# A change to a kernel

A Trainium2 kernel in raw Bass. Each change is traced through the code before it is run; then its result is given, and at the end why.

## The inputs

From the reference program:

~~~python
kernel_name = 'mk_gnn_resnorm_d2_gnn_r8_d2e7c8'
~~~

The reference program's inputs, by name, type and shape:

~~~text
x: float32 [6250, 64]
src: int32 [206250]
dst: int32 [206250]
edge_attr_64: float32 [206250, 64]
L0_gnn_W_l1: float32 [64, 128]
L0_gnn_b_l1: float32 [128]
L0_gnn_W_r1: float32 [64, 128]
L0_gnn_W_l2: float32 [128, 128]
L0_gnn_b_l2: float32 [128]
L0_gnn_W_r2: float32 [128, 128]
L0_gnn_W_out: float32 [128, 64]
L0_gnn_b_out: float32 [64]
L1_gnn_u: float32 [256, 64]
L1_gnn_W1a: float32 [128, 64]
L1_gnn_b1a: float32 [64]
L1_gnn_W1b: float32 [64, 64]
L1_gnn_b1b: float32 [64]
L1_gnn_W2a: float32 [192, 64]
L1_gnn_b2a: float32 [64]
L1_gnn_W2b: float32 [64, 64]
L1_gnn_b2b: float32 [64]
~~~

## The kernel

This version passes the check below. Parts that the changes do not touch are left out, as marked.

~~~python
from contextlib import ExitStack
import math
import concourse.bass as bass
from concourse import mybir
F32 = mybir.dt.float32
BF16 = mybir.dt.bfloat16
FP16 = mybir.dt.float16
I32 = mybir.dt.int32
I16 = mybir.dt.int16
ALU = mybir.AluOpType
ACT = mybir.ActivationFunctionType
AX_X = mybir.AxisListType.X
P = 128
N = 6250
E = 206250
F = 64
H = 128
EPS = 1e-5
ALPHA = 1.6732632423543772848170429916717
SCALE = 1.0507009873554804934193349852946
LN_ALPHA = math.log(ALPHA)
# ... lines 22 to 32 stand in the diff
SB_GROUPS = 56
SBN = SB_GROUPS * GROUP
NSB = 14
PAIRS = NSB // 2
# ... lines 37 to 44 stand in the diff
EJ = EG // P
NEG = -(-E // EG)
# ... lines 47 to 51 left out
GN = 250
GE = 1250
# ... lines 54 to 59 stand in the diff
        return nc.dram_tensor(name, shape, dt, kind="Internal").ap()
    table = dram("edge_table", [TROWS, 2 * ROW], F32)
    firsts_d = dram("first_dst", [P, RPP], I16)
    coarse_d = dram("coarse_dst", [P], I16)
    A_d = dram("counts_matrix", [NSB, P, SRC_BLOCKS * SBN], FP16)
    hp_d = dram("h1_parts", [3, NPAD, H], BF16)
    h1_d = dram("h1_rows", [NPAD, H], F32)
    p_d = dram("source_terms", [NPAD, F], F32)
    with ExitStack() as ctx:
        def sb(name, shape, dt):
            return ctx.enter_context(nc.sbuf_tensor(name, shape, dt))
        def sem(name):
            return ctx.enter_context(nc.semaphore(name))
# ... lines 73 to 116 stand in the diff
        agg3S = sb("agg3S", [F + 1, 2, SBN], F32)
        xm = sb("xm", [CH, 2, NCH, F], F32)
        xTs = sb("xTs", [P, SBN], F32)
        Wl1s = sb("Wl1s", [P, H], F32)
        Wr1s = sb("Wr1s", [F + 1, H], F32)
# ... lines 122 to 128 left out
        hs = sb("hs", [CH, NCH, H], F32)
        ht = sb("ht", [CH, NCH, H], F32)
        hv = sb("hv", [CH, NCH, H], F32)
        hpart = sb("hpart", [CH, 3, NCH, H], BF16)
# ... lines 133 to 155 left out
        dst_i = over(4 * EPP, EPP, I32)
        lane_i = over(8 * EPP, EPP, I32)
        blk_i = over(12 * EPP, EPP, I32)
        grp_i = over(16 * EPP, EPP, I32)
        comb = over(24 * EPP, 2 * EPP, F32).rearrange("p (r c) -> p r c", c=2 * ROW)
        code_a = over(32 * EPP, EPP, F32)
# ... lines 162 to 166 left out
        at = [0]
# ... lines 168 to 195 left out
        hr = iota_i[0:CH, :].bitcast(F32).rearrange("p (c f) -> p c f", f=H)
# ... lines 197 to 203 left out
        cnt_ps = [bank(f"cnt_ps{i}", [P, 512]) for i in range(2)]
        agg_ps = bank("agg_ps", [P, 512])
        agg3_ps = bank("agg3_ps", [P, 512])
        u_ps = bank("u_ps", [P, 512])
        v_ps = bank("v_ps", [P, 512])
        t_ps = bank("t_ps", [P, 512])
        t2_ps = bank("t2_ps", [P, 512])
        pads_set = sem("pads_set")
        dst_in, src_in, x_in, w_in, w2_in = sem("dst_in"), sem("src_in"), sem("x_in"), sem("w_in"), sem("w2_in")
        iota_set = sem("iota_set")
        consts = sem("consts")
        firsts_made, firsts_out, firsts_in = sem("firsts_made"), sem("firsts_out"), sem("firsts_in")
        table_made, table_out = sem("table_made"), sem("table_out")
        x1_made = sem("x1_made")
        dve0 = sem("dve0")
# ... lines 219 to 227 stand in the diff
        agg_ready, agg_moved = sem("agg_ready"), sem("agg_moved")
        A_stored = [sem("A_stored0"), sem("A_stored1")]
        xm_in = [sem("xm_in0"), sem("xm_in1")]
        xT_ready, xT_moved, uv_ready, layer_dve, h_ready, h_split, h_stored = (sem(n) for n in (
            "xT_ready", "xT_moved", "uv_ready", "layer_dve", "h_ready", "h_split", "h_stored"))
        sp_at, pool_at, act_at, pe_at, dve_at = sem("sp_at"), sem("pool_at"), sem("act_at"), sem("pe_at"), sem("dve_at")
        pool_dep, idx_made, zm_made = sem("pool_dep"), sem("idx_made"), sem("zm_made")
        part_in, parts_in = [sem(f"part_in{i}") for i in range(3)], sem("parts_in")
# ... lines 236 to 267 left out
        def Asb(half):
            return A_sb[:, half, :].rearrange("p (b n) -> p b n", n=SBN)
        def by_node(t, m):
            return t[bass.ds(m * SBN, SBN), :].rearrange("(c q) f -> q c f", q=CH)
# ... lines 272 to 292 left out
        def _(sp):
# ... lines 294 to 316 left out
            for to, frm in ((Wl2s, Wl2), (Wr2s, Wr2), (Wouts, Wout), (bl2s, bl2.partition_broadcast(CH)),
# ... lines 318 to 322 left out
                sp.dma_start(to if isinstance(to, bass.AP) else to[:, :], frm).then_inc(w2_in, 16)
# ... lines 324 to 326 left out
            def store_h(m, half):
                sp.wait_ge(h_split, m + 1)
# ... lines 329 to 352 stand in the diff
                sp.dma_start(rows[0:LREST, LCH, :], x[LAST + LCH * CH:N, :]).then_inc(done, 16)
            last_rows(xm[:, 1], xm_in[1])
            def load_parts(parts, blocks, done):
                for part in parts:
                    sp.dma_start(Hsb[:, part, blocks, :], hp_d[part, blocks.start * P:blocks.stop * P, :].rearrange("(b p) f -> p b f", p=P)).then_inc(done, 16)
            early, late = slice(0, EARLY), slice(EARLY, SRC_BLOCKS)
            sp.wait_ge(hot_ready, NSB * SB_GROUPS)
            sp.wait_ge(h_stored, 64 * (NSB - 2))
# ... lines 361 to 368 left out
            def load_hx(m, half):
                at = NSB - 2 if isinstance(m, int) and m == 0 else m - 2
# ... lines 371 to 376 left out
            def superblock2(s, half, at_before=None):
# ... lines 378 to 381 left out
                if isinstance(s, int) and s == 1:
                    sp.dma_start(h1m[1][:, :, :], by_node(h1_d, NSB - 1)).then_inc(hx_in[1], 16)
                    last_rows(xm[:, 1], hx_in[1])
                else:
                    load_hx(s, half)
                sp.wait_ge(p_ready, s)
                sp.dma_start(by_node(p_d, s - 3 if at_before is None else at_before), pc[:, :, :]).then_inc(p_stored, 16)
# ... lines 389 to 396 stand in the diff
                sp.dma_start(to[:, 0:gE, :], frm[0:gE * EG].rearrange("(g p j) -> p g j", p=P, j=EJ)).then_inc(edges_in, 16)
                sp.dma_start(to[0:ETAIL // EJ, gE, :], frm[gE * EG:gE * EG + ETAIL // EJ * EJ].rearrange("(p j) -> p j", j=EJ)).then_inc(edges_in, 16)
# ... lines 399 to 402 left out
            with sp.Fori(1, PAIRS - 1) as j:
# ... lines 404 to 488 left out
        def _(pool):
# ... lines 490 to 493 left out
            pool.iota(iota_i[:, :], [[1, 512]], 0, 0).then_inc(iota_set, 1)
            pool.memset(ident[:, :], 0.0).then_inc(iota_set, 1)
            pool.memset(zrow[:, :], 0.0).then_inc(iota_set, 1)
            pool.memset(X3[:, :, F:F + 1], 1.0).then_inc(iota_set, 1)
            pool.memset(cnt_sel[:, :], 0.0).then_inc(iota_set, 1)
            pool.wait_ge(iota_set, 5)
            pool.affine_select(out=ident[:, :], in_=ident[:, :], compare_op=ALU.not_equal, fill=1.0,
# ... lines 501 to 508 stand in the diff
            pool.memset(ones_r[:, :], 1.0).then_inc(ones_set, 1)
# ... lines 510 to 566 stand in the diff
            with pool.Fori(2, NSB) as m:
                pool.wait_ge(x2_ready, m + 3)
                pool.sem_inc(pool_at, 1)
# ... lines 570 to 590 left out
            def gather(g, k):
                for j in range(EJ):
                    pool.indirect_dma_start(
                        out=gath[k][:, j * F:(j + 1) * F], out_offset=None, in_=p_d,
                        in_offset=bass.IndirectOffsetOnAxis(ap=src_cur[k][:, j:j + 1], axis=0)).then_inc(gath_in[k], 16)
# ... lines 596 to 610 left out
            with pool.If_ne(pool.to_reg(left), 0):
                edges_end(pool)
                pool.memset(acc[:, :], 0.0).then_inc(ge_zero, 1)
                def general_gather(g):
                    pool.wait_ge(ge_idx, g + 1)
                    pool.sem_inc(pool_at, 1)
                    for j in range(EJ):
                        pool.indirect_dma_start(
                            out=gath[0][:, j * F:(j + 1) * F], out_offset=None, in_=p_d,
                            in_offset=bass.IndirectOffsetOnAxis(ap=src_cur[0][:, j:j + 1], axis=0)).then_inc(ge_rows, 16)
                with pool.Fori(0, NEG - 1) as g:
# ... lines 622 to 625 left out
                pool.wait_ge(ge_added, NEG + 1)
# ... lines 627 to 681 stand in the diff
                act.wait_ge(hT_turned, m + 1)
                act.activation(hTs[:, :], t_ps[:, 0:SBN], ACT.Copy).then_inc(hT_moved, 1)
                act.wait_ge(h2_turned, m + 1)
                act.activation(h2T, t2_ps[:, 0:SBN], ACT.Copy).then_inc(h2_moved, 1)
                act.wait_ge(var_ready, m + 1)
                act.activation(st[:, 3, :], st[:, 2, :], ACT.Sqrt, bias=eps_t[0:CH, 0:1], scale=1.0 / F).then_inc(std_ready, 1)
# ... lines 688 to 792 left out
            for i, a in enumerate(HALVES4):
                act.wait_ge(var4, i + 1)
                act.activation(st4[:, 2, a], st4[:, 1, a], ACT.Sqrt, bias=eps_t[0:CH, 0:1], scale=1.0 / F).then_inc(std4, 1)
        @block.tensor
        def _(pe):
# ... lines 798 to 818 stand in the diff
                    pe.wait_ge(xm_in[half], 16 * (m // 2 + 1) + (16 if m == NSB - 1 else 0))
                else:
                    pe.wait_ge(xm_in[half], (m - half) * 8 + 16)
                if not isinstance(m, int) or m > 0:
                    pe.wait_ge(h_ready, m)
                pe.sem_inc(pe_at, 1)
# ... lines 825 to 882 stand in the diff
            pe.wait_ge(h_ready, NSB)
            pe.wait_ge(chk_made, 1)
            pe.matmul(t2_ps[0:1, 0:1], chk[0:CH, 0:1], ones_c[0:CH, :], start=True, stop=True, skip_group_check=True).then_inc(chk_sum, 1)
            pe.transpose(t_ps[0:F, 0:F], W1bs[:, :], ident[0:F, 0:F])
            pe.matmul(v_ps[0:F, 0:1], W1bs[:, :], shift_b[:, 0:1], start=True, stop=True, skip_group_check=True).then_inc(wt_turned, 1)
# ... lines 888 to 969 left out
            for b in range(BODIES):
                layer2(NSB - 1, b, 1)
            left = pe.value_load(flag_i[0:1, 0:1], min_val=0, max_val=1)
            with pe.If_ne(pe.to_reg(left), 0):
# ... lines 974 to 980 stand in the diff
                general_ends(pe)
            pe.wait_ge(base_made, 1)
            pe.matmul(t2_ps[:, 0:NEG], ones_r[:, :], base_f[:, :], start=True, stop=True).then_inc(bases_ready, 1)
            pe.wait_ge(chkB_made, 3)
            pe.matmul(t2_ps[0:1, 0:1], chk[:, 7:8], ones_c[:, :], start=True, stop=True).then_inc(chkB_sum, 1)
            zb, sbk = [cnt_ps[0], cnt_ps[1], agg_ps], [agg3_ps, u_ps, v_ps]
# ... lines 987 to 1087 left out
        def _(dve):
            n0 = [0]
            def step(ins):
                n0[0] += 1
                ins.then_inc(dve0, 1)
                dve.wait_ge(dve0, n0[0])
            dve.sem_inc(x2_ready, 2)
# ... lines 1095 to 1142 stand in the diff
                return ap.unsqueeze(2).to_broadcast([CH, NCH, f])
            def every(ap, f):
                return ap.unsqueeze(1).to_broadcast([CH, NCH, f])
            def layer(m, at=None):
                general = at is not None
                at = m if at is None else at
                i = [0]
                def link(ins):
                    i[0] += 1
                    ins.then_inc(layer_dve, 1)
                    dve.wait_ge(layer_dve, m * 4 + i[0])
                dve.wait_ge(uv_ready, m + 1)
                link(dve.tensor_scalar(ctmp[:, :], t_ps[0:CH, SBN:SBN + NCH], 1.0, None, ALU.max))
# ... lines 1156 to 1174 stand in the diff
            step(dve.tensor_tensor(xr, x3, X12[:, :, 0:F], ALU.subtract))
            step(dve.tensor_copy(X12[:, :, F:2 * F], xr))
            step(dve.tensor_tensor(xr, xr, X12[:, :, F:2 * F], ALU.subtract))
# ... lines 1178 to 1194 stand in the diff
            def inverses(i):
                dve.tensor_scalar(inv[:, :, :], cnt_all[:, :, :], 1.0, None, ALU.max).then_inc(inv_made, 1)
# ... lines 1197 to 1221 left out
            def layer2(m, half, at=None):
                i = [0]
                at = m if at is None else at
# ... lines 1225 to 1311 left out
            def make_hot(g, k):
                if not isinstance(g, int) or g >= RING:
                    dve.wait_ge(seg_ready, g - RING + 1)
                dve.tensor_tensor(hot[k % RING], iota_w[:, :].unsqueeze(1).to_broadcast([P, EJ, WIN]),
                                  drel[:, bass.ds(g, 1), :].rearrange("p a j -> p (a j)").unsqueeze(2).to_broadcast([P, EJ, WIN]),
                                  ALU.is_equal).then_inc(hot_made, 1)
            def make_message(g, k):
                dve.wait_ge(selu_act, g * 2 + 2)
                e3, r3 = (b[k % 2].rearrange("p (j f) -> p j f", f=F) for b in (ex, rl))
# ... lines 1321 to 1433 left out
~~~

## The check

Each version is built for the chip and then run in the instruction-level simulator with its race detector on. The run must end, and the outputs must be finite and agree with the reference within bounds. A version can fail by a data race, a semaphore race, a deadlock, NaN or inf, wrong values, a read of memory that it has not written, or a refusal by the build. The simulator fills memory that was never written with NaN and refuses most reads of bytes that still belong to an earlier tile.

## Change 1, to the kernel above

~~~diff
--- before.py
+++ after.py
@@ -22,11 +22,12 @@
 SRC_BLOCKS = -(-N // P)
 EARLY = 42
 GROUP = 8
-CODES = SRC_BLOCKS * GROUP
-CHUNKS = 3
-ROW = 32
-WROWS = CHUNKS * P // ROW
-EPP = 51 * ROW
+PAIR = 2
+SUB = GROUP // PAIR
+CODES = SRC_BLOCKS * PAIR
+ROW = 16
+WROWS = P // ROW
+EPP = 102 * ROW
 TROWS = P * EPP // ROW
 RPP = EPP // ROW
 NO_NODE = 20000
@@ -37,8 +38,12 @@
 BODIES = 7
 BG = SB_GROUPS // BODIES
 BH = SRC_BLOCKS // BODIES
-SLOTS = 8
+SLOTS = 16
+AT_ONCE = 4
 CH = 112
+SETS = 2
+NSETS = NSB * SETS
+SBW = SB_GROUPS * SUB
 NCH = SBN // CH
 NPAD = NSB * SBN
 EG = 1024
@@ -54,6 +59,7 @@
 assert N % GN == 0 and E % GE == 0
 assert EARLY * P == (NSB - 2) * SBN
 assert NPAD >= N and SRC_BLOCKS == BODIES * BH and NCH * CH == SBN
+assert SETS * CH == SBW and SB_GROUPS % SLOTS == SLOTS // 2
 def build(nc, x, src, dst, edge_attr, Wl1, bl1, Wr1, Wl2, bl2, Wr2, Wout, bout,
           u, W1a, b1a, W1b, b1b, W2a, b2a, W2b, b2b, out):
     def dram(name, shape, dt):
@@ -73,44 +79,44 @@
         def bank(name, shape, dt=F32):
             return ctx.enter_context(nc.psum_tensor(name, shape, dt))
         A_sb = sb("A_sb", [P, 2, SRC_BLOCKS * SBN], FP16)
-        wT = CHUNKS * 8 * P // 2
+        wT = NSB * SBW // 2
         ar1 = sb("arena1", [P, 3 * SRC_BLOCKS * H // 2 + 2 * NCH * H + NCH * F], F32)
         w1 = SRC_BLOCKS * 2 * F // 2
         w2 = w1 + SRC_BLOCKS * (F + 2) // 2
         X12 = ar1[:, 0:w1].bitcast(BF16).rearrange("p (b f) -> p b f", f=2 * F)
         X3 = ar1[:, w1:w2].bitcast(BF16).rearrange("p (b f) -> p b f", f=F + 2)[:, :, 0:F + 1]
-        laneT = ar1[:, w2:w2 + wT].bitcast(FP16).rearrange("p (g k) -> p g k", k=CHUNKS)
-        codeT = ar1[:, w2 + wT:w2 + 2 * wT].bitcast(FP16).rearrange("p (g k) -> p g k", k=CHUNKS)
+        laneT = ar1[:, w2:w2 + wT].bitcast(FP16)
+        codeT = ar1[:, w2 + wT:w2 + 2 * wT].bitcast(FP16)
         Hsb = ar1[:, 0:3 * SRC_BLOCKS * H // 2].bitcast(BF16).rearrange("p (a b f) -> p a b f", a=3, f=H)
-        wl = SLOTS * CHUNKS * P // 2
-        wc = wl + SLOTS * CHUNKS * CODES // 2
+        wl = SLOTS * SUB * P // 2
+        wc = wl + SLOTS * SUB * CODES // 2
         ar2 = sb("arena2", [P, max(wc + P // 4, 2 * NSB * NCH * F)], F32)
-        lane_hot = ar2[:, 0:wl].bitcast(FP16).rearrange("p (s n c) -> p s n c", s=SLOTS, c=CHUNKS)
-        code_hot = ar2[:, wl:wc].bitcast(FP16).rearrange("p (s n c) -> p s n c", s=SLOTS, c=CHUNKS)
+        lane_hot = ar2[:, 0:wl].bitcast(FP16).rearrange("p (s n c) -> p s n c", n=P, c=2)
+        code_hot = ar2[:, wl:wc].bitcast(FP16).rearrange("p (s n c) -> p s n c", n=CODES, c=2)
         junk = ar2[:, wc:wc + P // 4].bitcast(mybir.dt.uint8)
         x2all = ar2[0:CH, 0:NSB * NCH * F].rearrange("p (m c f) -> p m c f", c=NCH, f=F)
         q2all = ar2[0:CH, NSB * NCH * F:2 * NSB * NCH * F].rearrange("p (m c f) -> p m c f", c=NCH, f=F)
-        wf = P // 2 + 4 * RPP
-        ww = wf + WROWS * 2 * ROW
-        wr = ww + 2 * WROWS * ROW
+        wf = P // 2 + NSETS * RPP // 2
+        ww = wf + SETS * WROWS * 2 * ROW
+        wr = ww + 2 * SETS * P
         ar3 = sb("arena3", [P, max(wr, 2 * NEG * EJ)], F32)
-        win = ar3[:, wf:ww].rearrange("p (r c) -> p r c", c=2 * ROW)
-        rel = ar3[:, ww:wr].rearrange("p (a n) -> p a n", a=2)
         coarse = ar3[:, 0:P // 2].bitcast(I16)
-        fine = ar3[:, P // 2:P // 2 + 4 * RPP].bitcast(I16).rearrange("p (n r) -> p n r", n=8)
+        fine = ar3[:, P // 2:wf].bitcast(I16).rearrange("p (n r) -> p n r", n=NSETS)
+        win = ar3[0:CH, wf:ww].rearrange("p (i r c) -> p i r c", i=SETS, c=2 * ROW)
+        rel = ar3[0:CH, ww:wr].rearrange("p (a i n) -> p a i n", a=2, i=SETS)
         src_e = ar3[:, 0:NEG * EJ].bitcast(I32).rearrange("p (g j) -> p g j", j=EJ)
         dst_e = ar3[:, NEG * EJ:2 * NEG * EJ].bitcast(I32).rearrange("p (g j) -> p g j", j=EJ)
         drel = ar3[:, NEG * EJ:2 * NEG * EJ].rearrange("p (g j) -> p g j", j=EJ)
-        rows12 = sb("rows12", [P, 1, WROWS], I32)
-        below = sb("below", [P, 8], F32)
-        part_of = sb("part_of", [P, 8], I32)
-        part_row = sb("part_row", [P, 8], F32)
-        start = sb("start", [P, 8], F32)
-        iota_code = sb("iota_code", [P, CODES, CHUNKS], FP16)
+        rows = sb("rows", [CH, SETS, WROWS], I32)
+        below = sb("below", [CH, NSETS], F32)
+        part_of = sb("part_of", [CH, NSETS], I32)
+        part_row = sb("part_row", [CH, NSETS], F32)
+        start = sb("start", [CH, NSETS], F32)
+        iota_code = sb("iota_code", [P, P, 2], FP16)
         iota_i = sb("iota_i", [P, 512], I32)
         iota_w = sb("iota_w", [P, WIN], F32)
-        thr = sb("thr", [P, 8], F32)
-        code0 = sb("code0", [P, 8], F32)
+        thr = sb("thr", [CH, NSETS], F32)
+        code0 = sb("code0", [CH, NSETS], F32)
         ident = sb("ident", [P, P], F32)
         zrow = sb("zrow", [P, 512], BF16)
         aggS = sb("aggS", [P, 2, SBN], F32)
@@ -219,9 +225,10 @@
         rows_ready, win_in, rel_ready, win_turned, win_moved = (sem(n) for n in (
             "rows_ready", "win_in", "rel_ready", "win_turned", "win_moved"))
         lane_made, lane_moved = sem("lane_made"), sem("lane_moved")
-        parts_found, fine_in = sem("parts_found"), sem("fine_in")
+        parts_found, coarse_found = sem("parts_found"), sem("coarse_found")
+        fine_in = [sem("fine_in0"), sem("fine_in1")]
         win_dve = sem("win_dve")
-        x_ones, relu_made = sem("x_ones"), sem("relu_made")
+        x_ones, relu_made, h_relu = sem("x_ones"), sem("relu_made"), sem("h_relu")
         hot_ready = sem("hot_ready")
         groups_summed = sem("groups_summed")
         counts_moved = sem("counts_moved")
@@ -329,24 +336,20 @@
                 sp.dma_start(by_node(h1_d, m), hs[:, :, :]).then_inc(h_stored, 16)
                 for part in range(3):
                     sp.dma_start(by_node(hp_d[part], m), hpart[:, part, :, :]).then_inc(h_stored, 16)
-            def superblock(s, half, layer):
-                if layer:
-                    if not isinstance(s, int):
-                        sp.wait_ge(xT_ready, s - 3)
-                    sp.dma_start(xm[:, half, :, :], by_node(x, s - 2)).then_inc(xm_in[half], 16)
+            def superblock(s, half):
+                if not isinstance(s, int) or s >= 1:
+                    if not isinstance(s, int) or s >= 3:
+                        sp.wait_ge(xT_ready, s - 2)
+                    sp.dma_start(xm[:, 1 - half, :, :], by_node(x, s - 1)).then_inc(xm_in[1 - half], 16)
                 sp.wait_ge(counts_moved, (s + 1) * SB_GROUPS + 2)
                 sp.dma_start(A_d[bass.ds(s, 1), :, :].rearrange("a p n -> (a p) n"), A_sb[:, half, :]).then_inc(A_stored[half], 16)
-                if layer:
+                if not isinstance(s, int) or s >= 2:
                     store_h(s - 2, half)
-            superblock(0, 0, False)
-            superblock(1, 1, False)
-            superblock(2, 0, True)
-            superblock(3, 1, True)
+            for s in range(4):
+                superblock(s, s % 2)
             with sp.Fori(2, PAIRS) as pair:
-                superblock(pair * 2, 0, True)
-                superblock(pair * 2 + 1, 1, True)
-            sp.wait_ge(xT_ready, NSB - 3)
-            sp.dma_start(xm[:, 0, :, :], by_node(x, NSB - 2)).then_inc(xm_in[0], 16)
+                superblock(pair * 2, 0)
+                superblock(pair * 2 + 1, 1)
             sp.wait_ge(xT_ready, NSB - 2)
             def last_rows(rows, done):
                 sp.dma_start(rows[:, 0:LCH, :], x[LAST:LAST + LCH * CH, :].rearrange("(c q) f -> q c f", q=CH)).then_inc(done, 16)
@@ -389,8 +392,8 @@
             superblock2(1, 1, NSB - 2)
             superblock2(2, 0, NSB - 1)
             sp.wait_ge(firsts_in, 16)
-            sp.wait_ge(rows_ready, PAIRS + 1)
-            sp.wait_ge(win_turned, PAIRS + 1)
+            sp.wait_ge(rows_ready, NSB)
+            sp.wait_ge(win_turned, NSB)
             sp.wait_ge(pads_set, 6)
             gE = NEG - 1
             for to, frm in ((src_e, src), (dst_e, dst)):
@@ -501,8 +504,8 @@
                                base=0, pattern=[[-1, P]], channel_multiplier=1).then_inc(iota_set, 1)
             pool.affine_select(out=cnt_sel[:, :], in_=cnt_sel[:, :], compare_op=ALU.not_equal, fill=1.0,
                                base=-F, pattern=[[0, 1]], channel_multiplier=1).then_inc(iota_set, 1)
-            pool.iota(thr[:, :], [[GROUP * P, 8]], 0, GROUP, allow_small_or_imprecise_dtypes=True).then_inc(iota_set, 1)
-            pool.iota(code0[:, :], [[P, 8]], 0, 1, allow_small_or_imprecise_dtypes=True).then_inc(iota_set, 1)
+            pool.iota(thr[:, :], [[PAIR * CH, NSETS]], 0, PAIR, allow_small_or_imprecise_dtypes=True).then_inc(iota_set, 1)
+            pool.iota(code0[:, :], [[CH, NSETS]], 0, 1, allow_small_or_imprecise_dtypes=True).then_inc(iota_set, 1)
             pool.memset(shift_b[:, :], -SCALE * ALPHA).then_inc(ones_set, 1)
             pool.memset(ln_alpha[:, :], LN_ALPHA).then_inc(ones_set, 1)
             pool.memset(eps_t[:, :], EPS).then_inc(ones_set, 1)
@@ -510,57 +513,60 @@
             pool.memset(ones_c[:, :], 1.0).then_inc(ones_set, 1)
             pool.wait_ge(firsts_out, 32)
             pool.wait_ge(parts_found, 1)
-            for n in range(8):
-                pool.indirect_dma_start(
-                    out=fine[:, n, :], out_offset=None, in_=firsts_d,
-                    in_offset=bass.IndirectOffsetOnAxis(ap=part_of[:, n:n + 1], axis=0)).then_inc(fine_in, 16)
+            def gather_fine(first, end, done):
+                for n in range(first, end):
+                    pool.indirect_dma_start(
+                        out=fine[0:CH, n, :], out_offset=None, in_=firsts_d,
+                        in_offset=bass.IndirectOffsetOnAxis(ap=part_of[:, n:n + 1], axis=0)).then_inc(done, 16)
+            def gather_windows(m):
+                pool.wait_ge(rows_ready, m + 1)
+                if not isinstance(m, int) or m > 0:
+                    pool.wait_ge(rel_ready, m * (SETS + 1))
+                pool.sem_inc(pool_at, 1)
+                for i in range(SETS):
+                    for j in range(WROWS):
+                        pool.indirect_dma_start(
+                            out=win[:, i, j, :], out_offset=None, in_=table,
+                            in_offset=bass.IndirectOffsetOnAxis(ap=rows[:, i, j:j + 1], axis=0)).then_inc(win_in, 16)
+            def split_h(m):
+                pool.wait_ge(h_relu, m + 1)
+                if not isinstance(m, int) or m > 0:
+                    pool.wait_ge(h_stored, m * 64)
+                pool.sem_inc(pool_at, 1)
+                pool.tensor_copy(hpart[:, 0], hs[:, :, :]).then_inc(pool_dep, 1)
+                pool.wait_ge(pool_dep, m * 4 + 1)
+                pool.sem_inc(pool_at, 1)
+                pool.tensor_tensor(hr[:, :, :], hs[:, :, :], hpart[:, 0], ALU.subtract).then_inc(pool_dep, 1)
+                pool.wait_ge(pool_dep, m * 4 + 2)
+                pool.sem_inc(pool_at, 1)
+                pool.tensor_copy(hpart[:, 1], hr[:, :, :]).then_inc(pool_dep, 1)
+                pool.wait_ge(pool_dep, m * 4 + 3)
+                pool.sem_inc(pool_at, 1)
+                pool.tensor_tensor(hr[:, :, :], hr[:, :, :], hpart[:, 1], ALU.subtract).then_inc(pool_dep, 1)
+                pool.wait_ge(pool_dep, m * 4 + 4)
+                pool.sem_inc(pool_at, 1)
+                pool.tensor_copy(hpart[:, 2], hr[:, :, :]).then_inc(h_split, 1)
+            gather_fine(0, 2 * SETS, fine_in[0])
             pool.wait_ge(table_out, 16)
-            def gather_windows(n):
-                pool.wait_ge(rows_ready, n + 1)
-                pool.sem_inc(pool_at, 1)
-                for j in range(WROWS):
-                    pool.indirect_dma_start(
-                        out=win[:, j, :], out_offset=None, in_=table,
-                        in_offset=bass.IndirectOffsetOnAxis(ap=rows12[:, 0, j:j + 1], axis=0)).then_inc(win_in, 16)
-            def split_h(m):
-                pool.wait_ge(h_ready, m + 1)
-                pool.wait_ge(h_stored, m * 64)
-                pool.sem_inc(pool_at, 1)
-                seq = [lambda: pool.tensor_scalar(hs[:, :, :], hs[:, :, :], 0.0, None, ALU.max),
-                       lambda: pool.tensor_copy(hpart[:, 0], hs[:, :, :]),
-                       lambda: pool.tensor_tensor(hr[:, :, :], hs[:, :, :], hpart[:, 0], ALU.subtract),
-                       lambda: pool.tensor_copy(hpart[:, 1], hr[:, :, :]),
-                       lambda: pool.tensor_tensor(hr[:, :, :], hr[:, :, :], hpart[:, 1], ALU.subtract),
-                       lambda: pool.tensor_copy(hpart[:, 2], hr[:, :, :])]
-                for i, op in enumerate(seq):
-                    if i < 5:
-                        op().then_inc(pool_dep, 1)
-                        pool.wait_ge(pool_dep, m * 5 + (i + 1))
-                        pool.sem_inc(pool_at, 1)
-                    else:
-                        op().then_inc(h_split, 1)
             gather_windows(0)
-            pool.wait_ge(win_turned, 1)
+            gather_fine(2 * SETS, NSETS, fine_in[1])
             gather_windows(1)
-            pool.wait_ge(win_turned, 2)
             gather_windows(2)
+            gather_windows(3)
+            gather_windows(4)
             split_h(0)
-            split_h(1)
-            with pool.Fori(2, PAIRS) as pair:
-                pool.wait_ge(win_turned, pair + 1)
-                pool.sem_inc(pool_at, 1)
-                gather_windows(pair + 1)
-                split_h(pair * 2 - 2)
-                split_h(pair * 2 - 1)
-            pool.wait_ge(rows_ready, PAIRS + 1)
-            pool.wait_ge(win_turned, PAIRS + 1)
+            with pool.Fori(3, NSB - 2) as m:
+                gather_windows(m + 2)
+                split_h(m - 2)
+            pool.wait_ge(rows_ready, NSB)
+            pool.wait_ge(win_turned, NSB)
             pool.memset(src_e[:, NEG - 1, :], 0).then_inc(pads_set, 1)
             pool.memset(dst_e[:, NEG - 1, :], NO_NODE).then_inc(pads_set, 1)
-            split_h(NSB - 2)
-            split_h(NSB - 1)
+            for m in range(NSB - 4, NSB):
+                split_h(m)
             pool.wait_ge(hot_ready, NSB * SB_GROUPS)
             pool.wait_ge(groups_summed, NSB * SB_GROUPS + SLOTS)
-            pool.wait_ge(win_turned, PAIRS + 1)
+            pool.wait_ge(win_turned, NSB)
             for m in range(2):
                 pool.wait_ge(x2_ready, m + 3)
                 pool.tensor_copy(x2all[:, NSB - 2 + m, :, :], x2c[:, :, :]).then_inc(x2_kept, 1)
@@ -627,55 +633,66 @@
         @block.scalar
         def _(act):
             act.wait_ge(iota_set, 9)
-            act.activation(iota_code[:, :, :], iota_i[:, 0:CODES].unsqueeze(2).to_broadcast([P, CODES, CHUNKS]), ACT.Copy, bias=1.0).then_inc(consts, 1)
+            act.activation(iota_code[:, :, :], iota_i[:, 0:P].unsqueeze(2).to_broadcast([P, P, 2]), ACT.Copy, bias=1.0).then_inc(consts, 1)
             act.activation(iota_w[:, :], iota_i[:, 0:WIN], ACT.Copy).then_inc(consts, 1)
             act.wait_ge(lane_made, 1)
             act.activation(comb[:, :, 0:ROW], lane_i.rearrange("p (r c) -> p r c", c=ROW), ACT.Copy).then_inc(lane_moved, 1)
             act.wait_ge(x_in, 32)
             act.activation(X12[:, :, 0:F], x_rows.rearrange("p (b f) -> p b f", f=F), ACT.Copy).then_inc(x1_made, 1)
-            def move_windows(n):
-                act.wait_ge(win_turned, n + 1)
+            def move_windows(m):
+                act.wait_ge(win_turned, m + 1)
                 act.sem_inc(act_at, 1)
-                cols = bass.ds(n * P, P)
-                act.activation(laneT[:, cols, :], t_ps[:, 0:CHUNKS * P].rearrange("p (k g) -> p g k", g=P), ACT.Copy).then_inc(win_moved, 1)
-                act.activation(codeT[:, cols, :], t2_ps[:, 0:CHUNKS * P].rearrange("p (k g) -> p g k", g=P), ACT.Relu).then_inc(win_moved, 1)
+                act.activation(laneT[:, bass.ds(m * SBW, SBW)], t2_ps[:, 0:SBW], ACT.Copy).then_inc(win_moved, 1)
+                act.activation(codeT[:, bass.ds(m * SBW, SBW)], t2_ps[:, SBW:2 * SBW], ACT.Relu).then_inc(win_moved, 1)
             def move_xT(m):
                 act.wait_ge(xT_ready, m + 1)
                 act.activation(xTs[0:F, :], t_ps[0:F, 0:SBN], ACT.Copy).then_inc(xT_moved, 1)
+            def relu_h(m):
+                act.wait_ge(h_ready, m + 1)
+                if not isinstance(m, int) or m > 0:
+                    act.wait_ge(h_stored, m * 64)
+                act.sem_inc(act_at, 1)
+                act.activation(hs[:, :, :], hv[:, :, :], ACT.Relu).then_inc(h_relu, 1)
             def move_agg(s, half):
                 act.wait_ge(agg_ready, s + 1)
                 act.activation(aggS[:, half, :], agg_ps[:, 0:SBN], ACT.Copy).then_inc(agg_moved, 1)
                 act.activation(agg3S[:, half, :], agg3_ps[0:F + 1, 0:SBN], ACT.Copy).then_inc(agg_moved, 1)
-            def superblock(s, half, mult=True, layer=True):
+            def move_counts(s, half, first, end):
                 dest = Asb(half)
-                with act.Fori(0, BODIES) as b:
+                with act.Fori(first, end) as b:
                     for k in range(BG):
                         act.wait_ge(groups_summed, (s * BODIES + b) * BG + (k + 1 + SLOTS))
                         act.sem_inc(act_at, 1)
-                        act.activation(dest[:, :, bass.ds((b * BG + k) * GROUP, GROUP)],
-                                       cnt_ps[k % 2][:, 0:CODES].rearrange("p (b j) -> p b j", j=GROUP),
+                        act.activation(dest[:, :, bass.ds((b * BG + k) * GROUP, GROUP)].rearrange("p b (w j) -> p b w j", j=PAIR),
+                                       cnt_ps[k % 2][:, 0:SUB * CODES].rearrange("p (w b j) -> p b w j", w=SUB, j=PAIR),
                                        ACT.Copy).then_inc(counts_moved, 1)
-                if mult:
+            def superblock(s, half):
+                known = isinstance(s, int)
+                if not known or s >= 2:
+                    act.wait_ge(A_stored[half], s // 2 * 16 if known else (s - half) * 8)
+                    move_xT(s - 2)
+                move_counts(s, half, 0, 3)
+                if not known or s < NSB - 1:
+                    move_windows(s + 1)
+                if not known or s >= 2:
+                    relu_h(s - 2)
+                move_counts(s, half, 3, BODIES)
+                if not known or s >= 1:
                     move_agg(s - 1, 1 - half)
-                if layer:
-                    move_xT(s - 2)
             move_windows(0)
-            superblock(0, 0, False, False)
-            move_windows(1)
-            superblock(1, 1, True, False)
-            def pair_of(pair):
-                act.wait_ge(A_stored[0], pair * 16)
-                act.sem_inc(act_at, 1)
+            for s in range(3):
+                superblock(s, s % 2)
+            superblock(3, 1)
+            with act.Fori(2, PAIRS - 1) as pair:
                 superblock(pair * 2, 0)
-                move_windows(pair + 1)
-                act.wait_ge(A_stored[1], pair * 16)
-                act.sem_inc(act_at, 1)
                 superblock(pair * 2 + 1, 1)
-            with act.Fori(1, PAIRS) as pair:
-                pair_of(pair)
+            superblock(NSB - 2, 0)
+            superblock(NSB - 1, 1)
             move_xT(NSB - 2)
+            relu_h(NSB - 2)
             move_agg(NSB - 1, 1)
             move_xT(NSB - 1)
+            relu_h(NSB - 1)
             act.wait_ge(wt_turned, 1)
             act.activation(WbT[:, 0:F], t_ps[0:F, 0:F], ACT.Copy, scale=SCALE).then_inc(wt_moved, 1)
             def layer2(m, s=None):
@@ -798,21 +815,16 @@
             pe.sem_inc(groups_summed, SLOTS)
             pe.sem_inc(counts_moved, 2)
             pe.wait_ge(iota_set, 9)
-            def turn_windows(n):
-                pe.wait_ge(rel_ready, (n + 1) * 2)
-                if not isinstance(n, int) or n > 0:
-                    pe.wait_ge(win_moved, n * 2)
-                for k in range(CHUNKS):
-                    pe.transpose(t_ps[:, k * P:(k + 1) * P], rel[:, 0, k * P:(k + 1) * P], ident[:, :])
-                for k in range(CHUNKS):
-                    ins = pe.transpose(t2_ps[:, k * P:(k + 1) * P], rel[:, 1, k * P:(k + 1) * P], ident[:, :])
+            def turn_windows(m):
+                pe.wait_ge(rel_ready, (m + 1) * (SETS + 1))
+                if not isinstance(m, int) or m > 0:
+                    pe.wait_ge(win_moved, m * 2)
+                for i in range(SETS):
+                    pe.transpose(t2_ps[:, i * CH:(i + 1) * CH], rel[:, 0, i, :], ident[0:CH, 0:CH])
+                for i in range(SETS):
+                    ins = pe.transpose(t2_ps[:, SBW + i * CH:SBW + (i + 1) * CH], rel[:, 1, i, :], ident[0:CH, 0:CH])
                 ins.then_inc(win_turned, 1)
-            def open_agg(s):
-                if not isinstance(s, int) or s > 0:
-                    pe.wait_ge(agg_moved, s * 2)
-                pe.matmul(agg_ps[:, 0:SBN], zrow[:, 0:P], zrow[:, 0:SBN], start=True, stop=False, skip_group_check=True)
-                pe.matmul(agg3_ps[:, 0:SBN], zrow[:, 0:P], zrow[:, 0:SBN], start=True, stop=False, skip_group_check=True)
-            def layer(m, half, arrived=None):
+            def turn_x(m, half, arrived=None):
                 if arrived is not None:
                     pe.wait_ge(gl_in, arrived)
                 elif isinstance(m, int):
@@ -825,58 +837,72 @@
                 for c in range(NCH):
                     ins = pe.transpose(t_ps[0:F, c * CH:(c + 1) * CH], xm[:, half, c, :], ident[0:CH, 0:CH])
                 ins.then_inc(xT_ready, 1)
+            def layer(m, half, general=False):
                 pe.wait_ge(agg_moved, m * 2 + 2)
                 for c in range(NCH):
                     cols = slice(c * CH, (c + 1) * CH)
-                    if arrived is None:
+                    if not general:
                         pe.matmul(u_ps[0:CH, c * H:(c + 1) * H], aggS[:, half, cols], Wl1s[:, :], start=True, stop=False, skip_group_check=True)
-                    pe.matmul(u_ps[0:CH, c * H:(c + 1) * H], agg3S[0:F, half, cols], Wl1s[0:F, :], start=arrived is not None, stop=True, skip_group_check=True)
+                    pe.matmul(u_ps[0:CH, c * H:(c + 1) * H], agg3S[0:F, half, cols], Wl1s[0:F, :], start=general, stop=True, skip_group_check=True)
                 pe.wait_ge(xT_moved, m + 1)
                 for c in range(NCH):
                     pe.matmul(t_ps[0:CH, SBN + c:SBN + c + 1], agg3S[:, half, c * CH:(c + 1) * CH], cnt_sel[:, :], start=True, stop=True)
                 for c in range(NCH):
                     ins = pe.matmul(v_ps[0:CH, c * H:(c + 1) * H], xTs[0:F + 1, c * CH:(c + 1) * CH], Wr1s[:, :], start=True, stop=True)
                 ins.then_inc(uv_ready, 1)
-            def superblock(s, half, build=True, mult=True, with_layer=True, bodies=(0, BODIES)):
-                if mult and bodies[0] == 0:
-                    open_agg(s - 1)
+            def count_group(s, half, k):
+                G = s * SB_GROUPS + (k + 1)
+                pe.wait_ge(hot_ready, G)
+                pe.wait_ge(counts_moved, G)
+                at = (half * SLOTS // 2 + k) % SLOTS * SUB // 2
+                for c in range(SUB):
+                    ins = pe.matmul(cnt_ps[k % 2][:, c * CODES:(c + 1) * CODES], lane_hot[:, at + c // 2, :, c % 2],
+                                    code_hot[:, at + c // 2, :, c % 2], start=True, stop=True)
+                ins.then_inc(groups_summed, 1)
+            def aggregate(half, blk):
+                rhs = Asb(half)[:, blk, :]
+                pe.matmul(agg_ps[:, 0:SBN], X12[:, blk, :], rhs, start=(blk == 0), stop=(blk == SRC_BLOCKS - 1), skip_group_check=True)
+                ins = pe.matmul(agg3_ps[0:F + 1, 0:SBN], X3[:, blk, :], rhs, start=(blk == 0), stop=(blk == SRC_BLOCKS - 1), skip_group_check=True)
+                if blk == SRC_BLOCKS - 1:
+                    ins.then_inc(agg_ready, 1)
+            def superblock(s, half):
+                known = isinstance(s, int)
+                if not known or s >= 2:
+                    turn_x(s - 2, half)
+                for k in range(BG):
+                    count_group(s, half, k)
+                if not known or s >= 2:
+                    layer(s - 2, half)
+                if not known or s >= 1:
+                    pe.wait_ge(agg_moved, s * 2 - 2) if not known or s >= 2 else None
                     pe.wait_ge(counts_moved, s * SB_GROUPS + 2)
                     pe.sem_inc(pe_at, 1)
-                with pe.Fori(*bodies) as b:
-                    for k in range(BG):
-                        if build:
-                            G = (s * BODIES + b) * BG + (k + 1)
-                            pe.wait_ge(hot_ready, G)
-                            pe.wait_ge(counts_moved, G)
-                            for c in range(CHUNKS):
-                                ins = pe.matmul(cnt_ps[k % 2][:, 0:CODES], lane_hot[:, k % SLOTS, :, c],
-                                                code_hot[:, k % SLOTS, :, c], start=(c == 0), stop=(c == CHUNKS - 1))
-                            ins.then_inc(groups_summed, 1)
-                        if mult and k < BH:
-                            rhs = Asb(1 - half)[:, bass.ds(b * BH + k, 1), :].rearrange("p a n -> p (a n)")
-                            l1 = X12[:, bass.ds(b * BH + k, 1), :].rearrange("p a n -> p (a n)")
-                            l2 = X3[:, bass.ds(b * BH + k, 1), :].rearrange("p a n -> p (a n)")
-                            pe.matmul(agg_ps[:, 0:SBN], l1, rhs, start=False, stop=True, skip_group_check=True)
-                            pe.matmul(agg3_ps[0:F + 1, 0:SBN], l2, rhs, start=False, stop=True, skip_group_check=True)
-                if mult and bodies[1] == BODIES:
-                    pe.matmul(agg3_ps[0:F + 1, 0:SBN], zrow[:, 0:F + 1], zrow[:, 0:SBN], start=False, stop=True, skip_group_check=True).then_inc(agg_ready, 1)
-                if with_layer and not (s == NSB and bodies[1] == BODIES if isinstance(s, int) else False):
-                    layer(s - 2, half)
+                    aggregate(1 - half, 0)
+                for k in range(BG, SB_GROUPS):
+                    count_group(s, half, k)
+                    if k == 3 * BG - 1 and (not known or s < NSB - 1):
+                        turn_windows(s + 1)
+                    if not known or s >= 1:
+                        aggregate(1 - half, k - BG + 1)
             turn_windows(0)
-            superblock(0, 0, mult=False, with_layer=False)
-            turn_windows(1)
-            superblock(1, 1, with_layer=False)
+            superblock(0, 0)
+            superblock(1, 1)
             pe.wait_ge(w_in, 64)
             pe.wait_ge(x_ones, 1)
             superblock(2, 0)
-            turn_windows(2)
             superblock(3, 1)
-            with pe.Fori(2, PAIRS) as pair:
+            with pe.Fori(2, PAIRS - 1) as pair:
                 superblock(pair * 2, 0)
-                turn_windows(pair + 1)
                 superblock(pair * 2 + 1, 1)
-            superblock(NSB, 0, build=False, bodies=(0, 3))
-            superblock(NSB, 0, build=False, bodies=(3, BODIES))
+            superblock(NSB - 2, 0)
+            superblock(NSB - 1, 1)
+            turn_x(NSB - 2, 0)
+            layer(NSB - 2, 0)
+            pe.wait_ge(agg_moved, NSB * 2 - 2)
+            pe.wait_ge(counts_moved, NSB * SB_GROUPS + 2)
+            for blk in range(SRC_BLOCKS):
+                aggregate(1, blk)
+            turn_x(NSB - 1, 1)
             layer(NSB - 1, 1)
             pe.wait_ge(w2_in, 16 * 18)
             pe.wait_ge(ones_set, 5)
@@ -974,7 +1000,8 @@
                 general_begins(pe)
                 pe.wait_ge(x_ones, 2)
                 with pe.Fori(0, NSB) as m:
-                    layer(m + NSB, 0, m * 32 + 32)
+                    turn_x(m + NSB, 0, m * 32 + 32)
+                    layer(m + NSB, 0, True)
                 with pe.Fori(0, NSB) as m:
                     for b in range(BODIES):
                         layer2(m + NSB, b, 0, m * 48 + 48 + 32 * NSB)
@@ -1095,48 +1122,66 @@
             dve.memset(xTs[F:F + 1, :], 1.0).then_inc(x_ones, 1)
             dve.wait_ge(dst_in, 32)
             dve.tensor_copy(f16, dst_i.rearrange("p (r c) -> p r c", c=ROW)[:, :, 0]).then_inc(firsts_made, 1)
-            step(dve.tensor_scalar(grp_i, dst_i, 3, None, ALU.arith_shift_right))
+            step(dve.tensor_scalar(grp_i, dst_i, 1, None, ALU.arith_shift_right))
             dve.wait_ge(src_in, 32)
             dve.tensor_scalar(lane_i, src_i, P - 1, None, ALU.bitwise_and).then_inc(lane_made, 1)
             dve.tensor_scalar(blk_i, src_i, 7, None, ALU.arith_shift_right).then_inc(dve0, 1)
             n0[0] += 1
-            step(dve.scalar_tensor_tensor(code_a, grp_i, float(CODES - GROUP), dst_i, ALU.mult, ALU.add))
+            step(dve.scalar_tensor_tensor(code_a, grp_i, float(CODES - PAIR), dst_i, ALU.mult, ALU.add))
             r3 = lambda ap: ap.rearrange("p (r c) -> p r c", c=ROW)
-            step(dve.scalar_tensor_tensor(comb[:, :, ROW:2 * ROW], r3(blk_i), float(GROUP), r3(code_a), ALU.mult, ALU.add))
+            step(dve.scalar_tensor_tensor(comb[:, :, ROW:2 * ROW], r3(blk_i), float(PAIR), r3(code_a), ALU.mult, ALU.add))
             dve.sem_inc(table_made, 1)
             dve.wait_ge(iota_set, 9)
             dve.wait_ge(firsts_in, 16)
-            for n in range(8):
-                step(dve.tensor_scalar(junk, coarse, thr[:, n:n + 1], None, ALU.is_lt, ALU.add, accum_out=below[:, n:n + 1]))
+            for n in range(NSETS):
+                dve.tensor_scalar(junk[0:CH, :], coarse[0:CH, :], thr[:, n:n + 1], None, ALU.is_lt, ALU.add, accum_out=below[:, n:n + 1]).then_inc(coarse_found, 1)
+            dve.wait_ge(coarse_found, NSETS)
             dve.tensor_scalar(part_of[:, :], below[:, :], -1.0, 0.0, ALU.add, ALU.max).then_inc(parts_found, 1)
             step(dve.tensor_scalar(part_row[:, :], below[:, :], -1.0, 0.0, ALU.add, ALU.max))
             step(dve.tensor_scalar(part_row[:, :], part_row[:, :], float(RPP), -1.0, ALU.mult, ALU.add))
-            def find_windows(n, first=False):
-                dve.tensor_scalar(junk[:, 0:RPP], fine[:, bass.ds(n, 1), :].rearrange("p a r -> p (a r)"), thr[:, bass.ds(n, 1)], None, ALU.is_lt, ALU.add,
-                                  accum_out=below[:, bass.ds(n, 1)]).then_inc(win_dve, 1)
-                dve.wait_ge(win_dve, n * 2 + 1)
-                dve.tensor_scalar(start[:, bass.ds(n, 1)], below[:, bass.ds(n, 1)], part_row[:, bass.ds(n, 1)], 0.0, ALU.add, ALU.max).then_inc(win_dve, 1)
-                dve.wait_ge(win_dve, n * 2 + 2)
-                if not first:
-                    dve.wait_ge(win_in, n * (16 * WROWS))
-                dve.tensor_scalar(rows12[:, 0, :], iota_w[:, 0:WROWS], start[:, bass.ds(n, 1)], None, ALU.add).then_inc(rows_ready, 1)
-            def rel_windows(n):
-                dve.wait_ge(win_in, (n + 1) * (16 * WROWS))
-                r4 = rel.rearrange("p a (r c) -> p a r c", c=ROW)
-                dve.tensor_scalar(r4[:, 0], win[:, :, 0:ROW], 1.0, None, ALU.add).then_inc(rel_ready, 1)
-                dve.tensor_scalar(r4[:, 1], win[:, :, ROW:2 * ROW], code0[:, bass.ds(n, 1)], 2040.0, ALU.subtract, ALU.min).then_inc(rel_ready, 1)
-            def superblock(s, with_layer=True):
-                with dve.Fori(0, BODIES) as b:
-                    for k in range(0, BG, 2):
-                        g = s * SB_GROUPS + b * BG + k
-                        slots = slice(k % SLOTS, k % SLOTS + 2)
-                        dve.wait_ge(groups_summed, g + 2)
-                        for hot_rows, turned, n in ((lane_hot, laneT, P), (code_hot, codeT, CODES)):
-                            ins = dve.tensor_tensor(hot_rows[:, slots], iota_code[:, 0:n, :].unsqueeze(1).to_broadcast([P, 2, n, CHUNKS]),
-                                                    turned[:, bass.ds(g, 2), :].unsqueeze(2).to_broadcast([P, 2, n, CHUNKS]), ALU.is_equal)
-                        ins.then_inc(hot_ready, 2)
-                if with_layer:
+            def find_windows(m):
+                for i in range(SETS):
+                    n = bass.ds(m * SETS + i, 1)
+                    dve.tensor_scalar(junk[0:CH, 0:RPP], fine[0:CH, n, :].rearrange("p a r -> p (a r)"), thr[:, n], None, ALU.is_lt, ALU.add,
+                                      accum_out=below[:, n]).then_inc(win_dve, 1)
+                dve.wait_ge(win_dve, m * (2 * SETS) + SETS)
+                for i in range(SETS):
+                    n = bass.ds(m * SETS + i, 1)
+                    dve.tensor_scalar(start[:, n], below[:, n], part_row[:, n], 0.0, ALU.add, ALU.max).then_inc(win_dve, 1)
+                dve.wait_ge(win_dve, m * (2 * SETS) + 2 * SETS)
+                for i in range(SETS):
+                    ins = dve.tensor_scalar(rows[:, i, :], iota_w[0:CH, 0:WROWS], start[:, bass.ds(m * SETS + i, 1)], None, ALU.add)
+                ins.then_inc(rows_ready, 1)
+            def rel_windows(m):
+                dve.wait_ge(win_in, (m + 1) * (16 * SETS * WROWS))
+                if not isinstance(m, int) or m > 0:
+                    dve.wait_ge(win_turned, m)
+                dve.tensor_scalar(rel[:, 0].rearrange("p i (r c) -> p i r c", c=ROW), win[:, :, :, 0:ROW], 1.0, None, ALU.add).then_inc(rel_ready, 1)
+                for i in range(SETS):
+                    dve.tensor_scalar(rel[:, 1, i, :].rearrange("p (r c) -> p r c", c=ROW), win[:, i, :, ROW:2 * ROW],
+                                      code0[:, bass.ds(m * SETS + i, 1)], 2040.0, ALU.subtract, ALU.min).then_inc(rel_ready, 1)
+            def make_hot(s, half, first, end):
+                for t in range(first, end, AT_ONCE):
+                    g = s * SB_GROUPS + t
+                    at = (half * SLOTS // 2 + t) % SLOTS
+                    slots = slice(at * SUB // 2, (at + AT_ONCE) * SUB // 2)
+                    dve.wait_ge(groups_summed, g + AT_ONCE)
+                    for hot_rows, turned, n in ((lane_hot, laneT, P), (code_hot, codeT, CODES)):
+                        ins = dve.tensor_tensor(hot_rows[:, slots], iota_code[:, 0:n, :].unsqueeze(1).to_broadcast([P, AT_ONCE * SUB // 2, n, 2]),
+                                                turned[:, bass.ds(g * SUB, AT_ONCE * SUB)].rearrange("p (s c) -> p s c", c=2).unsqueeze(2).to_broadcast(
+                                                    [P, AT_ONCE * SUB // 2, n, 2]), ALU.is_equal)
+                    ins.then_inc(hot_ready, AT_ONCE)
+            def superblock(s, half):
+                known = isinstance(s, int)
+                dve.wait_ge(win_moved, s * 2 + 2)
+                make_hot(s, half, 0, SLOTS)
+                if not known or s >= 2:
                     layer(s - 2)
+                if not known or s < NSB - 1:
+                    rel_windows(s + 1)
+                if not known or s < NSB - 2:
+                    find_windows(s + 2)
+                make_hot(s, half, SLOTS, SB_GROUPS)
             def grid(ap, f):
                 return ap[0:CH, 0:NCH * f].rearrange("p (c f) -> p c f", f=f)
             def wide(ap, f):
@@ -1156,19 +1201,20 @@
                 link(dve.reciprocal(inv_c[:, :], ctmp[:, :]))
                 link(dve.tensor_tensor(ht[:, :, :], grid(u_ps, H), wide(inv_c[:, :], H), ALU.mult))
                 dve.tensor_tensor(cnt_all[:, bass.ds(at, 1), :].rearrange("p a c -> p (a c)"), t_ps[0:CH, SBN:SBN + NCH], zero_c[:, :], ALU.add).then_inc(layer_dve, 1)
-                if not isinstance(m, int) or m > 0:
+                if general:
                     dve.wait_ge(h_stored, m * 64)
-                if general:
                     dve.tensor_tensor(hv[:, :, :], ht[:, :, :], grid(v_ps, H), ALU.add).then_inc(relu_made, 1)
                     dve.wait_ge(relu_made, at + 1)
                     dve.tensor_scalar(hs[:, :, :], hv[:, :, :], 0.0, None, ALU.max).then_inc(h_ready, 1)
                 else:
-                    dve.tensor_tensor(hs[:, :, :], ht[:, :, :], grid(v_ps, H), ALU.add).then_inc(h_ready, 1)
+                    if not isinstance(m, int) or m > 0:
+                        dve.wait_ge(h_relu, m)
+                    dve.tensor_tensor(hv[:, :, :], ht[:, :, :], grid(v_ps, H), ALU.add).then_inc(h_ready, 1)
             dve.wait_ge(consts, 2)
             step(dve.memset(zero_c[:, :], 0.0))
             step(dve.tensor_scalar(code0[:, :], code0[:, :], float(CODES), -1.0, ALU.mult, ALU.add))
-            dve.wait_ge(fine_in, 16 * 8)
-            find_windows(0, True)
+            dve.wait_ge(fine_in[0], 16 * 2 * SETS)
+            find_windows(0)
             dve.wait_ge(x1_made, 1)
             x3 = x_rows.rearrange("p (b f) -> p b f", f=F)
             xr = x_rest.rearrange("p (b f) -> p b f", f=F)
@@ -1178,17 +1224,15 @@
             step(dve.tensor_copy(X3[:, :, 0:F], xr))
             rel_windows(0)
             find_windows(1)
-            dve.wait_ge(win_moved, 2)
-            superblock(0, False)
-            rel_windows(1)
-            superblock(1, False)
-            with dve.Fori(1, PAIRS) as pair:
-                find_windows(pair + 1)
-                dve.wait_ge(win_moved, pair * 2 + 2)
-                dve.sem_inc(dve_at, 1)
-                superblock(pair * 2)
-                rel_windows(pair + 1)
-                superblock(pair * 2 + 1)
+            for s in range(4):
+                if s == 0:
+                    dve.wait_ge(fine_in[1], 16 * (NSETS - 2 * SETS))
+                superblock(s, s % 2)
+            with dve.Fori(2, PAIRS - 1) as pair:
+                superblock(pair * 2, 0)
+                superblock(pair * 2 + 1, 1)
+            superblock(NSB - 2, 0)
+            superblock(NSB - 1, 1)
             layer(NSB - 2)
             layer(NSB - 1)
             all_counts = cnt_all[:, :, :].rearrange("p m c -> p (m c)")
~~~

### Trace

1. Hunks in order.
- Constants: PAIR 2, SUB 4, CODES 98, ROW 16, WROWS 8, EPP 1632 (as before), RPP 102, SLOTS 16, AT_ONCE 4, SETS 2, NSETS 28, SBW 224.
- Arenas 1-3: new views of laneT, codeT, hot tiles, fine, win, rel; small tiles become [112, 28].
- Semaphores: coarse_found, fine_in pair, h_relu.
- SP: x load one block earlier, unified superblock.
- Pool: thr/code0 patterns, gathers, split_h without relu.
- ACT: iota_code, move_windows from t2_ps only, relu_h, split move_counts.
- PE: turn_x split out of layer, count_group, unrolled aggregate.
- DVE: codes, 28 searches, find/rel/make_hot, layer writing hv.

2. Do the views fit? Arena 1: w2 = 3136 + 1617 = 4753, wT = 14*224/2 = 1568, end 7889 of 10688. Arena 2: wl = 4096, wc = 7232, plus 32 for junk: 7264 words against 7168 before, 384 bytes more. Arena 3: fine ends at 1492, win at 2004, rel at 2516, below 2*202*8 = 3232. iota_code shrinks from 2352 to 512 bytes, and six small tiles grow 80 bytes each. The net is smaller.

3. Are the codes right? `grp*(CODES-PAIR)+dst+blk*PAIR` gives 98*(dst>>1) + dst%2 + 2*blk. code0 = 98*(112n+p) - 1, so own edges become 1..98. A later pair gives 99 or more, capped at 2040 and exact in FP16; an earlier pair goes to 0 through Relu. iota_code holds 1..128 and lanes get +1. The values match.

4. Can a pair overflow its 128-edge window? Pairs average 66 edges. The start row wastes at most 16, leaving 112, about 5.7 deviations away for scattered destinations; the old window (264 of 352) had about 5.4. The last start is near row 12890, and 8 rows more stay below 13056. No overflow is expected.

5. The 28 coarse searches now run with no wait between them, each writing `junk[0:CH, :]`. Is that a race? Nobody reads junk, and the `below` columns are distinct. The Trainium skill describes VectorE as a strict FIFO whose next operation starts after the pipeline drains; its warning concerns read-after-write. `dve.wait_ge(coarse_found, NSETS)` protects the reads of below. The two searches inside find_windows have the same form, with `win_dve` at m*4+2 and m*4+4 before the reads. Write-after-write on one in-order engine stays a small residual doubt about the detector.

6. Fine rows: `fine_in[0]` gets 4*16 = 64, the wait is 64, and find_windows(0) and (1) read sets 0..3. `fine_in[1]` gets 24*16 = 384, waited before superblock 0, which first reads set 4. Both match.

7. Windows: a gather adds 2*8*16 = 256 to win_in. rel_windows(0) waits 256 and rel_windows(13) waits 3584. gather(m) waits rel_ready 3m, and each rel adds 1+2 = 3, so win is free. rows is rewritten by find_windows(s+2) only after rel_windows(s+1) has seen gather s+1 land. rel is rewritten after `win_turned, m`. t2_ps: PE waits `win_moved, m*2`; four 112-column transposes fill 448 of 512 columns. Operands are [112,128] with a [112,112] identity, legal.

8. Hot ring: g = 56s + t and half adds 8; 56 mod 16 = 8, so slots continue. For g = 16, the wait groups_summed >= 20 with the initial 16 means groups 0..3 are consumed. PE's `at` is 2 times the slot, and pair c takes row c//2, side c%2, the layout DVE wrote. Counts: four starts at 98-column offsets, 392 columns. A start clears bits but not data, and nothing there accumulates. cnt_ps reuse is closed by `counts_moved, G`. The ACT copy maps (w b j) to node g*8+2w+j, correct.

9. Aggregation: block 0 has start=True, blocks 1..48 follow at k = 8..55, and agg_ready increments at 48. Agg banks are reused after agg_moved 2s-2, which is move_agg(s-2). A_sb's half is overwritten by ACT in s after A_stored (16 at s=2, 32 at s=4, 96 at s=12) and after ACT's own earlier agg_ready wait. X12 and X3 are complete before rel_windows(0), through DVE steps and x1_made.

10. Layer: turn_x(m) waits h_ready m, so DVE is done with t_ps, u_ps and v_ps. The count matmul waits xT_moved m+1, so ACT is off t_ps. hv is rewritten after `h_relu, m`; hs after h_stored m*64 in relu_h; hpart after the same value in split_h. pool_dep adds 4 per split, and the waits m*4+1..4 agree.

11. Deadlock? Superblock s, middle trip s=6. PE: turn_x(4), groups 0..7, layer(4) needing agg_moved 10 (ACT at the end of s=5) and xT_moved 5 (ACT's first act in s=6). DVE: groups 0..15 hot, layer(4), then rel_windows(7), whose gather needs rows_ready 8 and rel_ready 21, both from DVE s=5. Pool reaches gather(7) at m=5, after split_h(2), available from s=4. Then groups 16..23, PE's turn_windows(7), ACT's move_windows(7) after 24 moved counts, relu_h(4) needing h_stored 256: store_h(3), SP in s=5 after split_h(3). Pool does split_h(3) right after gather(7). No cycle.

12. Ends. First: gathers 0..4 precede split_h(0); gather(4) needs find_windows(4) in s=2, where relu_h(0) also happens. Last: the loop covers gathers 5..13 and splits 1..9, the tail 10..13. find stops at 13 and rel at 13. SP loads x(12) in s=13, and last_rows waits xT_ready 12. PE's xm_in for m=13 is 112+16 = 128: six loads (96) plus 32. Final PE and ACT orders agree: turn_x(12), layer(12), aggregate, turn_x(13), layer(13).

13. Edge loads over arena 3 wait rows_ready 14 and win_turned 14, so fine, win and rel are dead. x2all over the hot tiles waits groups_summed 784+16. Hsb part 2 begins at word 6272, past X12 and X3, and hot_ready 784 covers codeT; waits for the other parts lie in left-out lines. Whether the general branch calls split_h is also left out; it runs only when the flag is set.

14. Weighing: no fault was followed to a failure. The riskiest new access is the reuse of hv/hs/hpart across DVE, ACT, Pool and SP, closed by `dve.wait_ge(h_relu, m)` and the h_stored waits. The remaining doubts are the unsynchronised junk writes and the left-out lines. The forecast is a pass.

Verdict before the run: it passes the check (chance of passing: 75 in 100).

### Result

The version failed with a data race.

~~~text
RaceCondition: Single-core race (core 0)
WRITE(arena2) without proper synchronization with prior op WRITE(arena2) which is DVE instruction #8, but this WRITE is only synchronized with DVE instructions through #7.
Prior Instruction I-10587 : DVE TensorScalarPtr wait:S[firsts_in]>=16 out=[dt.uint8@arena2_set+28928:[[29056, 112], [1, 128]], dt.float32@below_set:[[28, 112], [1, 1]]] in=[dt.int16@arena3_set:[[6464, 112], [1, 128]], dt.float32@thr_set:[[28, 112], [1, 1]]] op0=AluOpType.is_lt reverse0=False op1=AluOpType.add reverse1=False apply_transpose=False is_tensor_scalar_addr=False is_scalar_tensor_tensor=False is_tensor_tensor_scan=False negate_second_output=False  update:S[coarse_found]++1
Current Instruction I-10588 : DVE TensorScalarPtr out=[dt.uint8@arena2_set+28928:[[29056, 112], [1, 128]], dt.float32@below_set+1:[[28, 112], [1, 1]]] in=[dt.int16@arena3_set:[[6464, 112], [1, 128]], dt.float32@thr_set+1:[[28, 112], [1, 1]]] op0=AluOpType.is_lt reverse0=False op1=AluOpType.add reverse1=False apply_transpose=False is_tensor_scalar_addr=False is_scalar_tensor_tensor=False is_tensor_tensor_scan=False negate_second_output=False  update:S[coarse_found]++1
  Fi
~~~

## Why change 1 failed

Another version passed the same check. Against the failing version:

~~~diff
--- before.py
+++ after.py
@@ -90,10 +90,11 @@
         Hsb = ar1[:, 0:3 * SRC_BLOCKS * H // 2].bitcast(BF16).rearrange("p (a b f) -> p a b f", a=3, f=H)
         wl = SLOTS * SUB * P // 2
         wc = wl + SLOTS * SUB * CODES // 2
-        ar2 = sb("arena2", [P, max(wc + P // 4, 2 * NSB * NCH * F)], F32)
+        ar2 = sb("arena2", [P, max(wc + P // 2, 2 * NSB * NCH * F)], F32)
         lane_hot = ar2[:, 0:wl].bitcast(FP16).rearrange("p (s n c) -> p s n c", n=P, c=2)
         code_hot = ar2[:, wl:wc].bitcast(FP16).rearrange("p (s n c) -> p s n c", n=CODES, c=2)
-        junk = ar2[:, wc:wc + P // 4].bitcast(mybir.dt.uint8)
+        junk = ar2[:, wc:wc + P // 2].bitcast(mybir.dt.uint8).rearrange("p (i n) -> p i n", i=SETS)
+        junk_all = ar2[:, 0:NSETS * P // 4].bitcast(mybir.dt.uint8).rearrange("p (i n) -> p i n", i=NSETS)
         x2all = ar2[0:CH, 0:NSB * NCH * F].rearrange("p (m c f) -> p m c f", c=NCH, f=F)
         q2all = ar2[0:CH, NSB * NCH * F:2 * NSB * NCH * F].rearrange("p (m c f) -> p m c f", c=NCH, f=F)
         wf = P // 2 + NSETS * RPP // 2
@@ -1134,7 +1135,7 @@
             dve.wait_ge(iota_set, 9)
             dve.wait_ge(firsts_in, 16)
             for n in range(NSETS):
-                dve.tensor_scalar(junk[0:CH, :], coarse[0:CH, :], thr[:, n:n + 1], None, ALU.is_lt, ALU.add, accum_out=below[:, n:n + 1]).then_inc(coarse_found, 1)
+                dve.tensor_scalar(junk_all[0:CH, n, :], coarse[0:CH, :], thr[:, n:n + 1], None, ALU.is_lt, ALU.add, accum_out=below[:, n:n + 1]).then_inc(coarse_found, 1)
             dve.wait_ge(coarse_found, NSETS)
             dve.tensor_scalar(part_of[:, :], below[:, :], -1.0, 0.0, ALU.add, ALU.max).then_inc(parts_found, 1)
             step(dve.tensor_scalar(part_row[:, :], below[:, :], -1.0, 0.0, ALU.add, ALU.max))
@@ -1142,7 +1143,7 @@
             def find_windows(m):
                 for i in range(SETS):
                     n = bass.ds(m * SETS + i, 1)
-                    dve.tensor_scalar(junk[0:CH, 0:RPP], fine[0:CH, n, :].rearrange("p a r -> p (a r)"), thr[:, n], None, ALU.is_lt, ALU.add,
+                    dve.tensor_scalar(junk[0:CH, i, 0:RPP], fine[0:CH, n, :].rearrange("p a r -> p (a r)"), thr[:, n], None, ALU.is_lt, ALU.add,
                                       accum_out=below[:, n]).then_inc(win_dve, 1)
                 dve.wait_ge(win_dve, m * (2 * SETS) + SETS)
                 for i in range(SETS):
~~~

In the failing version, 28 searches in a row each write `junk[0:CH, :]`, with only `.then_inc(coarse_found, 1)`. The sole wait, `dve.wait_ge(coarse_found, NSETS)`, follows the loop. The message names I-10587 and I-10588. Both write arena2 at byte 28928, which is wc = 7232 words times 4, and their `below` columns differ (`below_set`, `below_set+1`). The second write is synchronised only through DVE instruction #7, and the first is #8. The rule, from the message, is that two VectorE writes to the same bytes need a wait or an explicit drain between them.

The kernel before the change wrapped each coarse search in `step(...)`, which waits on `dve0`.

The repair gives each coarse search its own row `junk_all[0:CH, n, :]`, laid over the still unused hot tiles. It splits `junk` into SETS rows for `find_windows`, whose two searches had the same fault (not run). The overlap is gone, so this cures it without a wait.

On a chip only the checker objects. No printed line reads junk, and no later tile shares words 7232 to 7263, since x2all and q2all end at word 7168. The order of the two writes therefore cannot reach an output. The Trainium skill's VectorE page reports stale reads for same-engine read-after-write; here the reads of `below` stand behind waits.

The trace in hindsight. Step 5 found the exact place and let it go: "Write-after-write on one in-order engine stays a small residual doubt about the detector." It assumed that VectorE's FIFO and drain order two writes for the check. The VectorE page says that the drain is a start-to-start gap, "**not** a data-visibility fence". The replaced line, `step(dve.tensor_scalar(junk, coarse, ...`, waited after every search, and the diff removes those waits while keeping one destination. That was the printed sign.

The step also named the two searches in `find_windows` as having the same form, then passed over them. Step 14 ranked this below the hv/hs/hpart reuse, although the overlap holds on every schedule.

Step 2 omitted that `rows` grows from 48 to 64 bytes per partition; the net is still smaller. The other recounted figures hold: wc 7232, 256 per window gather, fine_in 64 and 384, xm_in 128.

To carry over. When a change drops the wait after each of several VectorE instructions to batch them, check every output for overlap, including a scratch output that nobody reads: the race detector counts unsynchronised write-after-write on VectorE as a race.
